# A change to a kernel

A Trainium2 kernel in raw Bass. Each change is traced through the code before it is run; then its result is given, and at the end why.

## The inputs

From the reference program:

~~~python
kernel_name = 'mk_xattn_ffn_d1_seqx_r8_da9ce2'
~~~

The reference program's inputs, by name, type and shape:

~~~text
x: float32 [16, 64, 128]
ctx_1024: float32 [16, 64, 128]
L0_xattn_igate_kernel: float32 [384, 8]
L0_xattn_igate_bias: float32 [8]
L0_xattn_fgate_kernel: float32 [384, 8]
L0_xattn_fgate_bias: float32 [8]
L0_xattn_outnorm_weight: float32 [8, 16]
L0_ffn_g1: float32 [128]
L0_ffn_be1: float32 [128]
L0_ffn_mix_w: float32 [128, 128]
L0_ffn_mix_b: float32 [128]
L0_ffn_g2: float32 [128]
L0_ffn_be2: float32 [128]
L0_ffn_router_w: float32 [128, 8]
L0_ffn_w1: float32 [8, 128, 512]
L0_ffn_b1: float32 [8, 512]
L0_ffn_w2: float32 [8, 512, 128]
L0_ffn_b2: float32 [8, 128]
~~~

## The kernel

This version passes the check below. Parts that the changes do not touch are left out, as marked.

~~~python
from contextlib import ExitStack
import concourse.bass as bass
from concourse import mybir
ALU = mybir.AluOpType
ACT = mybir.ActivationFunctionType
AX = mybir.AxisListType
F32 = mybir.dt.float32
F32R = mybir.dt.float32r
BF16 = mybir.dt.bfloat16
B, S, E, NH = 16, 64, 128, 8
DH = E // NH
NT = B * S // 128
NX, F = 8, 512
FC = F // 128
# ... lines 15 to 20 stand in the diff
        self.engine, self.sem, self.n = engine, sem, 0
    def mark(self, instruction):
        instruction.then_inc(self.sem, 1)
        self.n += 1
    def wait(self):
        self.engine.wait_ge(self.sem, self.n)
    def then(self, instruction):
        self.mark(instruction)
        self.wait()
def build(nc, x, ctx_in, ig_k, ig_b, fg_k, fg_b, onorm_w, g1, be1, mix_w, mix_b, g2, be2,
          router_w, w1, b1, w2, b2, out):
    stack = ExitStack()
    with stack:
        def sb(name, shape, dt=F32):
            return stack.enter_context(nc.sbuf_tensor(name, shape, dt))
        def sem(name):
            return stack.enter_context(nc.semaphore(name))
        ident = sb("ident", [128, 128])
# ... lines 39 to 45 left out
        head_of_row = sb("head_of_row", [128, NH, 16])
        h8 = sb("h8", [128, NH])
# ... lines 48 to 54 stand in the diff
        x1 = comb_all[:, 0].rearrange("p (j e) -> p j e", e=E)
        cx = comb_all[:, 1].rearrange("p (j e) -> p j e", e=E)
        qn = comb_all[:, 2].rearrange("p (j e) -> p j e", e=E)
        q_t = comb_all[:, 3].rearrange("p (j b t) -> p j b t", b=2, t=S)
        k_m = comb_all[:, 4:6].rearrange("p a (j g b t) -> p (a j) g b t", g=2, b=2, t=S)
# ... lines 60 to 62 left out
        wq = sb("wq", [128, 2, 16])
        wc = sb("wc", [128, 2, 16])
        gbias = sb("gbias", [128, 16])
        onw = sb("onw", [128, E])
        vecs = sb("vecs", [36, 128])
        vecs_t = sb("vecs_t", [128, 36])
        mixw = sb("mixw", [128, E])
        mixb = sb("mixb", [1, E])
        rw = sb("rw", [128, NX])
        b2s = sb("b2s", [NX, E])
# ... lines 73 to 79 stand in the diff
        lnf = sb("lnf", [128, NT, NH])
        logf = sb("logf", [128, NT, NH])
        a_tok = sb("a_tok", [128, NT * NH])
        a_hi = sb("a_hi", [128, NT * NH], F32R)
# ... lines 84 to 90 left out
        topx_hi = sb("topx_hi", [128, NH, S], F32R)
        topx_lo = sb("topx_lo", [128, NH, S], F32R)
# ... lines 93 to 129 stand in the diff
        n2 = sb("n2", [128, TOK])
        n2_hi = sb("n2_hi", [128, TOK], F32R)
# ... lines 132 to 137 left out
        part = uc[:].rearrange("p a n -> p (a n)")
        acc = usq[:].rearrange("p a n -> p (a n)")
        base_b = nrow
        fin = y0
# ... lines 142 to 146 left out
        comb_dram = nc.dram_tensor("comb_dram", (NX, TOK), F32, kind="Internal").ap()
# ... lines 148 to 166 stand in the diff
        x1v = x1.rearrange("p j (g e) -> p j g e", g=2)
        cxv = cx.rearrange("p j (g e) -> p j g e", g=2)
        x2v = x.rearrange("(jp t) s e -> jp s t e", jp=2)
        outv = out.rearrange("(jp t) s e -> jp s t e", jp=2)
        def load_raw(eng, e, slot):
            if isinstance(e, int):
                a, b = w1[e], w2[e]
            else:
                a, b = w1[bass.ds(e, 1), :, :].squeeze(0), w2[bass.ds(e, 1), :, :].squeeze(0)
            eng.dma_start(raw[:, slot, 0:F], a).then_inc(ld_raw[slot], 16)
            eng.dma_start(raw[:, slot, F:2 * F].rearrange("p (c d) -> p c d", c=FC),
                          b.rearrange("(c p) d -> p c d", p=128)).then_inc(ld_raw[slot], 16)
        @blk.sync
        def _(sp):
# ... lines 181 to 186 stand in the diff
                                 kern.rearrange("(c g r) h -> r c g h", c=3, g=2)).then_inc(s["ld_gate"], 16)
            for n, bias in ((0, fg_b), (1, ig_b)):
                sp.dma_start(gbias[:, 8 * n:8 * n + 8],
# ... lines 190 to 202 stand in the diff
            sp.wait_ge(s["comb_out"], 16)
            for half in range(2):
                sp.dma_start(comb_all[:, 4 * half:4 * half + 4, :],
                             comb_dram[4 * half:4 * half + 4, :].rearrange("(a e) t -> a e t", a=1)
                             .to_broadcast([128, 4, TOK])).then_inc(s["comb_in"], 16)
            with sp.Fori(1, NX // 2) as i:
                for slot in range(2):
# ... lines 210 to 219 stand in the diff
            k.then(pool.memset(ident[:], 0.0))
            pool.affine_select(out=ident[:], in_=ident[:], compare_op=ALU.not_equal, fill=1.0, base=0,
                               pattern=[[-1, 128]], channel_multiplier=1).then_inc(s["c_ident"], 1)
# ... lines 223 to 227 left out
            pool.tensor_tensor(eye2[:], ident[:, 0:S], ident[:, S:128], ALU.add).then_inc(s["c_small"], 1)
# ... lines 229 to 232 left out
            k.then(pool.affine_select(out=e8[:], in_=e8[:], compare_op=ALU.is_ge, fill=0.0, base=0,
                                      pattern=[[-DH, NH]], channel_multiplier=1))
            k.then(pool.affine_select(out=e8[:], in_=e8[:], compare_op=ALU.is_ge, fill=0.0, base=DH - 1,
# ... lines 236 to 246 stand in the diff
            for b in range(2):
# ... lines 248 to 252 left out
            k.then(pool.affine_select(out=v, in_=v, compare_op=ALU.is_ge, fill=0.0, base=0,
# ... lines 254 to 279 stand in the diff
                                   ).then_inc(s["p_wlo"], 1)
            w_low(0, 0)
            w_low(1, 1)
            with pool.Fori(1, NX // 2) as i:
                for slot in range(2):
# ... lines 285 to 299 stand in the diff
            pv = ps[:, 2:4, :].rearrange("p a (j b t) -> p a j b t", j=4, b=2)
            for rh in range(2):
                for b in range(2):
# ... lines 303 to 308 stand in the diff
                               ACT.Copy).then_inc(s["a_q"], 1)
            act.wait_ge(s["c_v2zero"], 2)
# ... lines 311 to 330 left out
            def decay(j):
                act.wait_ge(s["t_l"], j + 1)
# ... lines 333 to 358 stand in the diff
                n, expert = 8 * i + g, 2 * i + g // FC
                first = isinstance(i, int)
                act.wait_ge(s["t_up"], n + 1)
                src = ps[:, 2 * (g % 2):2 * (g % 2) + 2, :].rearrange("p a n -> p (a n)")
                bias = b1_now[:, g // FC % 2, g % FC:g % FC + 1]
# ... lines 364 to 381 left out
                    hidden(i, g)
# ... lines 383 to 389 stand in the diff
            m.then_inc(s["v_small"], 1)
            dve.memset(ones_row[:], 1.0).then_inc(s["v_small"], 1)
# ... lines 392 to 395 left out
            for j in range(NT):
                dve.wait_ge(s["v_stats"], j + 1)
# ... lines 398 to 405 stand in the diff
            dve.wait_ge(s["ld_gate"], 96)
            dve.tensor_tensor(wc[:], wg[:, 1], wg[:, 2], ALU.add).then_inc(s["v_wc"], 1)
# ... lines 408 to 410 left out
            dve.memset(v2[:], 0.0).then_inc(s["c_v2zero"], 1)
            dve.wait_ge(s["c_v2zero"], 1)
# ... lines 413 to 418 stand in the diff
                j = ORDER[n]
                dve.wait_ge(s["a_q"], j // 4 + 1)
                dve.wait_ge(s["c_small"], 3)
                if n >= 4:
                    dve.wait_ge(s["t_qk"], n - 3)
                for rh in range(2):
                    rows = slice(64 * rh, 64 * rh + 64)
# ... lines 426 to 438 stand in the diff
            dve.wait_ge(s["t_cs"], 1)
# ... lines 440 to 447 left out
                dve.tensor_copy(a_hi[rows, :], a_blk[rows, b]).then_inc(s["v_ahl"], 1)
# ... lines 449 to 465 left out
            dve.tensor_tensor(m_full[:], ps[:, 7, 0:64], top_a[:], ALU.add).then_inc(s["v_m"], 1)
            def weigh(j):
                dve.wait_ge(s["t_qk"], j + 1)
                dve.wait_ge(s["a_dec"], j + 1)
                if j >= 2:
                    dve.wait_ge(s["t_pv"], j - 1)
                dve.tensor_tensor(cmat[:, j % 2].rearrange("p h s -> p (h s)"), ps[:, 2 + j % 2, :],
                                  dec[:, j % 2, :], ALU.mult).then_inc(s["v_c"], 1)
            def w_high(e, slot):
                dve.tensor_scalar(b1_now[:, slot, :], vecs_t[:, bass.ds(FC * e, FC)], 1.0, None, ALU.mult
                                  ).then_inc(s["v_b1"], 1)
                dve.wait_ge(ld_raw[slot], e_loaded(e, slot))
# ... lines 478 to 514 stand in the diff
                dve.wait_ge(s["ld_onw"], 16)
                k.then(dve.tensor_tensor(attw[:, h4], att[:, h4], onw[:, None, :].to_broadcast([128, 4, E]),
# ... lines 517 to 565 stand in the diff
            dve.tensor_reduce(rsm[:, 0], logits, axis=AX.X, op=ALU.max).then_inc(s["v_rt"], 1)
# ... lines 567 to 585 left out
            def h_low(g_base, g):
                n = g_base + g
                dve.wait_ge(s["a_hi"], n + 1)
                if not (isinstance(g_base, int) and n < 4):
# ... lines 590 to 601 stand in the diff
            h_low(0, 1)
            dve.memset(acc, 0.0).then_inc(s["v_comb_e"], 1)
            dve.wait_ge(s["t_b2"], NT)
            dve.tensor_tensor(base_b[:].rearrange("p t e -> p (t e)"), ps[:, 4:6, :].rearrange("p a n -> p (a n)"),
                              base[:].rearrange("p t e -> p (t e)"), ALU.add).then_inc(s["v_base"], 1)
# ... lines 607 to 633 stand in the diff
                dve.tensor_tensor(fin[:, h4], ps[:, half, :].rearrange("p (t e) -> p t e", e=E), base_b[:, h4],
                                  ALU.add).then_inc(s["v_fin"], 1)
        @blk.tensor
        def _(pe):
            pe.wait_ge(s["c_ident"], 1)
            pe.wait_ge(s["ld_ctx"], 48)
# ... lines 640 to 663 stand in the diff
                if n >= 2:
                    pe.wait_ge(s["v_c"], n - 1)
# ... lines 666 to 682 left out
            def values(n):
                j = ORDER[n]
# ... lines 685 to 691 stand in the diff
            pe.wait_ge(s["v_logf"], 1)
            pe.wait_ge(s["c_small"], 3)
# ... lines 694 to 699 stand in the diff
            pe.wait_ge(s["a_cblk"], 2)
            pe.wait_ge(s["a_vecs"], 1)
# ... lines 702 to 704 left out
            pe.wait_ge(s["v_topx"], 2)
            pe.wait_ge(s["v_ahl"], 4)
# ... lines 707 to 712 stand in the diff
            for jp in range(2):
                pe.matmul(ps[64 * jp:64 * jp + 64, 6, 128:192], m_full[:], iv[:, jp], start=True, stop=True
                          ).then_inc(s["t_em"], 1)
            log_decay(1)
            for j in range(NT):
# ... lines 718 to 720 left out
                if j + 2 < NT:
                    scores(j + 2)
# ... lines 723 to 747 stand in the diff
# ... lines 748 to 768 left out
            def down(g_base, g):
# ... lines 770 to 775 left out
                for half in range(2):
                    o = ps[:, bank + half, :]
                    cols = slice(512 * half, 512 * half + 512)
# ... lines 779 to 785 stand in the diff
# ... lines 786 to 812 left out
            with pe.Fori(1, NX // 2 - 1) as expert_pair:
                for g in range(8):
# ... lines 815 to 822 stand in the diff
# ... lines 823 to 839 left out
~~~

## The check

Each version is built for the chip and then run in the instruction-level simulator with its race detector on. The run must end, and the outputs must be finite and agree with the reference within bounds. A version can fail by a data race, a semaphore race, a deadlock, NaN or inf, wrong values, a read of memory that it has not written, or a refusal by the build. The simulator fills memory that was never written with NaN and refuses most reads of bytes that still belong to an earlier tile.

## Change 1, to the kernel above

~~~diff
--- before.py
+++ after.py
@@ -15,6 +15,8 @@
 TOK = B * S
 NEG = -1.0e30
 LOWEST = -3.0e38
+UW = DH + 2
+T_BANK, Z_BANK = (4, 0), (5, 2)
 ORDER = [jp * (NT // 2) + jh for jh in range(NT // 2) for jp in range(2)]
 class Steps:
     def __init__(self, engine, sem):
@@ -48,7 +50,6 @@
         e8 = sb("e8", [128, NH])
         e4 = sb("e4", [128, NH // 2])
         zeros = sb("zeros", [128, S])
-        minus_half = sb("minus_half", [128, 32])
         rank = sb("rank", [128, NX])
         ones_row = sb("ones_row", [1, 128])
         comb_all = sb("comb_all", [128, NX, TOK])
@@ -73,7 +74,8 @@
         stats = sb("stats", [128, NT, 6])
         mv = sb("mv", [128, NT, 2])
         rstd = sb("rstd", [128, NT])
-        v2 = sb("v2", [128, NT, NH, 2, DH + 1])
+        vsum = sb("vsum", [128, NT, NH])
+        v2 = sb("v2", [128, NT, NH, 2, UW])
         gates = sb("gates", [128, NT, 16])
         absf = sb("absf", [128, NT, NH])
         ef = sb("ef", [128, NT, NH])
@@ -93,37 +95,36 @@
         em = sb("em", [128, 4, 2, NH])
         dec = sb("dec", [128, 2, NH * S])
         cmat = sb("cmat", [128, 2, NH, S])
+        rs_in = sb("rs_in", [128, 7, 32])
+        rs_ln = sb("rs_ln", [128, 7, 32])
+        rs_0 = sb("rs_0", [128, 7, 32])
+        rs_h = sb("rs_h", [128, 7, 32])
+        rs_t = sb("rs_t", [128, 7, 32])
+        rs_q = sb("rs_q", [128, 7, 32])
         t1 = sb("t1", [128, 2, 32])
         nrm = sb("nrm", [128, 2, 32])
         rn = sb("rn", [128, 2, 32])
-        s16 = sb("s16", [128, 2, 32])
-        mu = sb("mu", [128, 2, 32])
         uc = sb("uc", [128, 2, 4 * E])
         usq = sb("usq", [128, 2, 4 * E])
         v16 = sb("v16", [128, 2, 32])
         rn2 = sb("rn2", [128, 2, 32])
         hv = sb("hv", [128, 2, 32])
-        hve = sb("hve", [128, 2, 32])
-        hr = sb("hr", [128, 2, 32])
         hf = sb("hf", [128, 2, 32])
+        hmean = sb("hmean", [128, 2, 32])
         h_f = sb("h_f", [128, 2, TOK])
         att = h_f[:, 0].rearrange("p (t e) -> p t e", e=E)
         attw = h_f[:, 1].rearrange("p (t e) -> p t e", e=E)
         x_mid = sb("x_mid", [128, NT, E])
         st1 = sb("st1", [128, NT, 6])
         mv1 = sb("mv1", [128, NT, 2])
-        ve1 = sb("ve1", [128, NT])
-        r1 = sb("r1", [128, NT])
-        r1sq = sb("r1sq", [128, NT])
-        vn = sb("vn", [128, NT])
-        r1b = sb("r1b", [128, NT])
+        r1 = sb("r1", [128, 2, 2, 4])
+        mr1 = sb("mr1", [128, 2, 4])
         y0 = sb("y0", [128, NT, E])
         nrow = sb("nrow", [128, NT, E])
         n_t = sb("n_t", [128, TOK])
         z = sb("z", [128, NT, E])
         st2 = sb("st2", [128, NT, 6])
         mv2 = sb("mv2", [128, NT, 2])
-        ve2 = sb("ve2", [128, NT])
         r2 = sb("r2", [128, NT])
         zn = sb("zn", [128, NT, E])
         base = sb("base", [128, NT, E])
@@ -148,19 +149,19 @@
         ps = stack.enter_context(nc.psum_tensor("ps", [128, 8, 512], F32))
         names = (
             "ld_x ld_ctx ld_gate ld_x2 ld_onw ld_vecs ld_mix ld_rw ld_raw0 ld_raw1 comb_out comb_in "
-            "out_done c_pool c_ident c_identr c_pick c_masks c_v2zero c_small c_blkzero c_kzero "
+            "out_done c_pool c_newt c_ident c_identr c_pick c_masks c_v2zero c_small c_blkzero c_kzero "
             "p_rstd p_head p_ln1 p_ln2 v_wq "
-            "v_stats v_q v_logf v_chain v_gates v_absf v_a v_ahl v_scan v_topx v_m v_qd v_c v_small v_h8 v_wc "
+            "v_stats v_rs v_vsum v_newton v_mr1 v_q v_logf v_chain v_gates v_absf v_a v_ahl v_scan v_topx v_m v_qd v_c v_small v_h8 v_wc "
             "v_rn v_uc v_v16 v_mv1 v_nrow v_mv2 v_zn v_n2lo v_rt v_comb v_lo v_comb_e v_whi v_b1 p_wlo v_base v_fin "
-            "a_k a_q a_v2 a_exp a_ln a_cblk a_em a_dec a_usq a_nt a_n2 a_rexp a_combt a_h a_hi a_vecs a_id "
+            "a_k a_q a_v2 a_exp a_ln a_cblk a_em a_dec a_usq a_rs a_y0 a_nt a_n2 a_rexp a_combt a_h a_hi a_vecs a_id "
             "t_ctx t_q t_gates t_cs t_at t_ct t_em t_vecs t_l t_qk t_pv t_nrow t_z t_n2 t_router t_combt t_b2 "
             "t_up t_down t_fin"
         ).split()
         s = {n: sem(n) for n in names}
         ld_raw = [s["ld_raw0"], s["ld_raw1"]]
         def u_half(half):
-            v = ps[:, 4 + 2 * half:6 + 2 * half, 0:2 * NH * (DH + 1)]
-            return v.rearrange("p j (c d) -> p j c d", d=DH + 1)
+            v = ps[:, 4 + 2 * half:6 + 2 * half, 0:2 * NH * UW]
+            return v.rearrange("p j (c d) -> p j c d", d=UW)
         blk = (stack.enter_context(nc.Block()))
         xv = x.rearrange("(j b) s (g e) -> b s j g e", b=2, g=2)
         cv = ctx_in.rearrange("(j b) s (g e) -> b s j g e", b=2, g=2)
@@ -181,6 +182,9 @@
             sp.dma_start(x1v[0:64], xv[0]).then_inc(s["ld_x"], 16)
             for g in range(2):
                 sp.dma_start(x1v[64:128, :, 1 - g], xv[1, :, :, g]).then_inc(s["ld_x"], 16)
+            sp.dma_start(cxv[0:64], cv[0]).then_inc(s["ld_ctx"], 16)
+            for g in range(2):
+                sp.dma_start(cxv[64:128, :, 1 - g], cv[1, :, :, g]).then_inc(s["ld_ctx"], 16)
             for half in range(2):
                 for n, kern in ((0, fg_k), (1, ig_k)):
                     sp.dma_start(wg[64 * half:64 * half + 64, :, :, 8 * n:8 * n + 8],
@@ -190,13 +194,16 @@
                              bias.rearrange("(a h) -> a h", a=1).to_broadcast([128, NH])).then_inc(s["ld_gate"], 16)
             for jp in range(2):
                 sp.dma_start(x2[64 * jp:64 * jp + 64], x2v[jp]).then_inc(s["ld_x2"], 16)
+            load_raw(sp, 0, 0)
+            sp.dma_start(vecs[0:32, :], b1.rearrange("e (c f) -> (e c) f", f=128)).then_inc(s["ld_vecs"], 16)
+            for n, v in enumerate((g1, be1, g2, be2)):
+                sp.dma_start(vecs[32 + n:33 + n, :], v.rearrange("(a n) -> a n", a=1)).then_inc(s["ld_vecs"], 16)
             sp.dma_start(onw[:], onorm_w.rearrange("h d -> (h d)").rearrange("(a n) -> a n", a=1)
                          .to_broadcast([128, E])).then_inc(s["ld_onw"], 16)
             sp.dma_start(mixw[:], mix_w).then_inc(s["ld_mix"], 16)
             sp.dma_start(mixb[:], mix_b.rearrange("(a n) -> a n", a=1)).then_inc(s["ld_mix"], 16)
             sp.dma_start(rw[:], router_w).then_inc(s["ld_rw"], 16)
             sp.dma_start(b2s[:], b2).then_inc(s["ld_rw"], 16)
-            load_raw(sp, 0, 0)
             load_raw(sp, 1, 1)
             sp.wait_ge(s["a_combt"], 2)
             sp.dma_start(comb_dram, comb_t[:]).then_inc(s["comb_out"], 16)
@@ -210,10 +217,12 @@
                     sp.wait_ge(s["v_whi"], 2 * i + slot - 1)
                     sp.wait_ge(s["p_wlo"], 2 * i + slot - 1)
                     load_raw(sp, 2 * i + slot, slot)
-            sp.wait_ge(s["v_fin"], 2)
-            for jp in range(2):
-                sp.dma_start(outv[jp], fin[64 * jp:64 * jp + 64]).then_inc(s["out_done"], 16)
-            sp.wait_ge(s["out_done"], 32)
+            for half in range(2):
+                h4 = slice(4 * half, 4 * half + 4)
+                sp.wait_ge(s["v_fin"], half + 1)
+                for jp in range(2):
+                    sp.dma_start(outv[jp, :, h4], fin[64 * jp:64 * jp + 64, h4]).then_inc(s["out_done"], 16)
+            sp.wait_ge(s["out_done"], 64)
         @blk.gpsimd
         def _(pool):
             k = Steps(pool, s["c_pool"])
@@ -236,11 +245,6 @@
                                       pattern=[[DH, NH]], channel_multiplier=-1))
             k.then(pool.tensor_scalar(e8[:], e8[:], DH ** -0.5, None, ALU.mult))
             pool.tensor_tensor(e4[:], e8[:, 0:4], e8[:, 4:8], ALU.add).then_inc(s["c_small"], 1)
-            pool.wait_ge(s["v_stats"], 2 * NT)
-            pool.wait_ge(s["v_small"], 4)
-            k.then(pool.tensor_scalar(rstd[:], mv[:, :, 1], 1e-5, None, ALU.add))
-            pool.tensor_tensor(rstd[:], rstd[:], minus_half[:, 0:NT], ALU.pow).then_inc(s["p_rstd"], 1)
-            pool.wait_ge(s["p_rstd"], 1)
             pool.affine_select(out=head_of_row[:], in_=head_of_row[:], compare_op=ALU.is_equal, fill=0.0, base=0,
                                pattern=[[-1, NH], [-NH, 16]], channel_multiplier=1).then_inc(s["c_masks"], 1)
             pool.wait_ge(s["c_masks"], 1)
@@ -254,26 +258,6 @@
                                       pattern=[[-NH, NT], [-64, 2], [0, S]], channel_multiplier=1))
             pool.affine_select(out=v, in_=v, compare_op=ALU.is_ge, fill=0.0, base=NH - 1,
                                pattern=[[NH, NT], [64, 2], [0, S]], channel_multiplier=-1).then_inc(s["c_pick"], 1)
-            for half in range(2):
-                pool.wait_ge(s["v_rn"], half + 1)
-                k.then(pool.tensor_tensor(rn2[:, half], rn[:, half], rn[:, half], ALU.mult))
-                pool.wait_ge(s["v_v16"], half + 1)
-                k.then(pool.tensor_tensor(hv[:, half], v16[:, half], rn2[:, half], ALU.mult))
-                k.then(pool.tensor_scalar(hve[:, half], hv[:, half], 1.0 / DH, 1e-6, ALU.mult, ALU.add))
-                k.then(pool.tensor_tensor(hr[:, half], hve[:, half], minus_half[:], ALU.pow))
-                pool.tensor_tensor(hf[:, half], hr[:, half], rn[:, half], ALU.mult).then_inc(s["p_head"], 1)
-                h4 = slice(4 * half, 4 * half + 4)
-                pool.wait_ge(s["v_mv1"], 8 * (half + 1))
-                k.then(pool.tensor_scalar(ve1[:, h4], mv1[:, h4, 1], 1e-5, None, ALU.add))
-                pool.tensor_tensor(r1[:, h4], ve1[:, h4], minus_half[:, 0:4], ALU.pow).then_inc(s["p_ln1"], 1)
-                pool.wait_ge(s["p_ln1"], 2 * half + 1)
-                k.then(pool.tensor_tensor(r1sq[:, h4], r1[:, h4], r1[:, h4], ALU.mult))
-                k.then(pool.tensor_tensor(vn[:, h4], mv1[:, h4, 1], r1sq[:, h4], ALU.mult))
-                k.then(pool.tensor_scalar(vn[:, h4], vn[:, h4], 1e-5, None, ALU.add))
-                pool.tensor_tensor(r1b[:, h4], vn[:, h4], minus_half[:, 0:4], ALU.pow).then_inc(s["p_ln1"], 1)
-                pool.wait_ge(s["v_mv2"], 8 * (half + 1))
-                k.then(pool.tensor_scalar(ve2[:, h4], mv2[:, h4, 1], 1e-5, None, ALU.add))
-                pool.tensor_tensor(r2[:, h4], ve2[:, h4], minus_half[:, 0:4], ALU.pow).then_inc(s["p_ln2"], 1)
             def w_low(e, slot):
                 pool.wait_ge(s["v_whi"], e + 1)
                 pool.tensor_tensor(w_lo[:, slot, :], raw[:, slot, :], w_hi[:, slot, :].bitcast(F32), ALU.subtract
@@ -285,15 +269,15 @@
                     w_low(2 * i + slot, slot)
         @blk.scalar
         def _(act):
-            act.dma_start(cxv[0:64], cv[0]).then_inc(s["ld_ctx"], 16)
-            for g in range(2):
-                act.dma_start(cxv[64:128, :, 1 - g], cv[1, :, :, g]).then_inc(s["ld_ctx"], 16)
-            act.dma_start(vecs[0:32, :], b1.rearrange("e (c f) -> (e c) f", f=128)).then_inc(s["ld_vecs"], 16)
-            for n, v in enumerate((g1, be1, g2, be2)):
-                act.dma_start(vecs[32 + n:33 + n, :], v.rearrange("(a n) -> a n", a=1)).then_inc(s["ld_vecs"], 16)
+            act.preload_act_table_set("natural_log_exp_and_others")
             act.wait_ge(s["c_ident"], 1)
             act.activation(ident_r[:], ident[:], ACT.Copy).then_inc(s["a_id"], 1)
             act.activation(ident_bf[:], ident[:], ACT.Copy).then_inc(s["a_id"], 1)
+            def rsqrt_guess(u, k, n):
+                act.wait_ge(s["v_rs"], k)
+                act.activation(rs_ln[:, u, 0:n], rs_in[:, u, 0:n], ACT.Ln).then_inc(s["a_rs"], 1)
+                act.wait_ge(s["a_rs"], 2 * k - 1)
+                act.activation(rs_0[:, u, 0:n], rs_ln[:, u, 0:n], ACT.Exp, scale=-0.5).then_inc(s["a_rs"], 1)
             act.wait_ge(s["t_ctx"], NT)
             act.wait_ge(s["c_kzero"], 1)
             kv = k_m.rearrange("p (a j) g b t -> p a j g b t", a=2)
@@ -303,6 +287,7 @@
                     for a in range(2):
                         act.activation(kv[64 * rh:64 * rh + 64, a, :, rh ^ b, b, :],
                                        pv[64 * rh:64 * rh + 64, a, :, b, :], ACT.Copy).then_inc(s["a_k"], 1)
+            rsqrt_guess(0, 1, NT)
             for a in range(2):
                 act.wait_ge(s["t_q"], 4 * (a + 1))
                 act.activation(q_t[:, 4 * a:4 * a + 4].rearrange("p j b t -> p (j b t)"), ps[:, a, :],
@@ -333,26 +318,43 @@
                 if j >= 2:
                     act.wait_ge(s["v_c"], j - 1)
                 act.activation(dec[:, j % 2, :], ps[:, j % 2, :], ACT.Exp).then_inc(s["a_dec"], 1)
-            for j in range(NT):
-                decay(j)
-                if j == 0:
+            def centred_squares(half):
+                act.wait_ge(s["v_uc"], half + 1)
+                act.activation(usq[:, half, :], uc[:, half, :], ACT.Square).then_inc(s["a_usq"], 1)
+            def first_norm(half):
+                act.wait_ge(s["v_mr1"], half + 1)
+                for i in range(4):
+                    act.activation(y0[:, 4 * half + i], x_mid[:, 4 * half + i], ACT.Identity,
+                                   bias=mr1[:, half, i:i + 1], scale=r1[:, half, 0, i:i + 1]).then_inc(s["a_y0"], 1)
+            def affine_t(half, out, col, sem_t, sem_a):
+                act.wait_ge(sem_t, 4 * (half + 1))
+                act.activation(out[:, 512 * half:512 * half + 512], ps[:, T_BANK[half], :], ACT.Identity,
+                               bias=vecs_t[:, col + 1:col + 2], scale=vecs_t[:, col:col + 1]).then_inc(sem_a, 1)
+            for n in range(NT):
+                decay(n)
+                if n == 0:
                     act.wait_ge(s["t_em"], 2)
                     act.activation(em[:].rearrange("p jh b h -> p b jh h"),
                                    ps[:, 6, 128:192].rearrange("p (b jh h) -> p b jh h", b=2, h=NH),
                                    ACT.Exp, scale=-1.0).then_inc(s["a_em"], 1)
-            for half in range(2):
-                act.wait_ge(s["v_uc"], half + 1)
-                act.activation(usq[:, half, :], uc[:, half, :], ACT.Square).then_inc(s["a_usq"], 1)
-                cols = slice(512 * half, 512 * half + 512)
-                act.wait_ge(s["t_nrow"], 4 * (half + 1))
-                act.wait_ge(s["a_vecs"], 1)
-                act.activation(n_t[:, cols], ps[:, half, :], ACT.Identity, bias=vecs_t[:, 33:34],
-                               scale=vecs_t[:, 32:33]).then_inc(s["a_nt"], 1)
-                act.wait_ge(s["t_n2"], 4 * (half + 1))
-                act.activation(n2[:, cols], ps[:, half, :], ACT.Identity, bias=vecs_t[:, 35:36],
-                               scale=vecs_t[:, 34:35]).then_inc(s["a_n2"], 1)
-                act.activation(n2_hi[:, cols], ps[:, half, :], ACT.Identity, bias=vecs_t[:, 35:36],
-                               scale=vecs_t[:, 34:35]).then_inc(s["a_n2"], 1)
+                if n == 5:
+                    centred_squares(0)
+                if n == 6:
+                    rsqrt_guess(1, 2, 32)
+            rsqrt_guess(3, 3, 8)
+            first_norm(0)
+            centred_squares(1)
+            affine_t(0, n_t, 32, s["t_nrow"], s["a_nt"])
+            rsqrt_guess(2, 4, 32)
+            rsqrt_guess(5, 5, 4)
+            rsqrt_guess(4, 6, 8)
+            first_norm(1)
+            affine_t(0, n2, 34, s["t_n2"], s["a_n2"])
+            affine_t(0, n2_hi, 34, s["t_n2"], s["a_n2"])
+            affine_t(1, n_t, 32, s["t_nrow"], s["a_nt"])
+            rsqrt_guess(6, 7, 4)
+            affine_t(1, n2, 34, s["t_n2"], s["a_n2"])
+            affine_t(1, n2_hi, 34, s["t_n2"], s["a_n2"])
             act.wait_ge(s["v_rt"], 2)
             act.activation(rt[:, 1], rt[:, 0], ACT.Exp).then_inc(s["a_rexp"], 1)
             def hidden(i, g):
@@ -383,7 +385,6 @@
         @blk.vector
         def _(dve):
             k = Steps(dve, s["v_chain"])
-            dve.memset(minus_half[:], -0.5).then_inc(s["v_small"], 1)
             dve.memset(zeros[:], 0.0).then_inc(s["v_small"], 1)
             for e in range(NX):
                 m = dve.memset(rank[:, e:e + 1], float(NX - e))
@@ -398,8 +399,25 @@
                 dve.bn_aggr(mv[:, j], stats[:, j]).then_inc(s["v_stats"], 1)
             dve.memset(a_blk[:], 0.0).then_inc(s["c_blkzero"], 1)
             dve.memset(c_blk[:], 0.0).then_inc(s["c_blkzero"], 1)
+            def rsqrt_begin(u, n, mark=True):
+                k.mark(dve.tensor_scalar(rs_h[:, u, 0:n], rs_in[:, u, 0:n], -0.5, None, ALU.mult))
+            def rsqrt_end(u, n, guess, dst, times=None):
+                dve.wait_ge(s["a_rs"], 2 * guess)
+                r0 = rs_0[:, u, 0:n]
+                k.mark(dve.tensor_tensor(rs_t[:, u, 0:n], r0, r0, ALU.mult))
+                if times is not None:
+                    k.mark(dve.tensor_tensor(rs_q[:, u, 0:n], r0, times, ALU.mult))
+                    r0 = rs_q[:, u, 0:n]
+                k.wait()
+                k.then(dve.tensor_tensor(rs_h[:, u, 0:n], rs_t[:, u, 0:n], rs_h[:, u, 0:n], ALU.mult))
+                dve.scalar_tensor_tensor(out=dst, in0=rs_h[:, u, 0:n], scalar=1.5, in1=r0, op0=ALU.add,
+                                         op1=ALU.mult).then_inc(s["v_newton"], 1)
             dve.wait_ge(s["v_stats"], 2 * NT)
-            dve.wait_ge(s["p_rstd"], 1)
+            dve.tensor_scalar(rs_in[:, 0, 0:NT], mv[:, :, 1], 1e-5, None, ALU.add).then_inc(s["v_rs"], 1)
+            dve.wait_ge(s["v_rs"], 1)
+            rsqrt_begin(0, NT)
+            rsqrt_end(0, NT, 1, rstd[:])
+            dve.wait_ge(s["v_newton"], 1)
             for j in range(NT):
                 dve.tensor_scalar(qn[:, j], x1[:, j], mv[:, j, 0:1], rstd[:, j:j + 1], ALU.subtract, ALU.mult
                                   ).then_inc(s["v_q"], 1)
@@ -413,6 +431,15 @@
             for b in range(2):
                 m = dve.memset(v2[64 * b:64 * b + 64, :, :, b, DH:DH + 1], 1.0)
             m.then_inc(s["c_v2zero"], 1)
+            dve.wait_ge(s["ld_ctx"], 48)
+            dve.tensor_reduce(vsum[:].rearrange("p j h -> p (j h)"), cx.rearrange("p j (h d) -> p (j h) d", d=DH),
+                              axis=AX.X, op=ALU.add).then_inc(s["v_vsum"], 1)
+            dve.wait_ge(s["v_vsum"], 1)
+            dve.tensor_scalar(v2[0:64, :, :, 0, DH + 1], vsum[0:64], 1.0 / DH, None, ALU.mult
+                              ).then_inc(s["v_vsum"], 1)
+            for g in range(2):
+                dve.tensor_scalar(v2[64:128, :, 4 * g:4 * g + 4, 1, DH + 1], vsum[64:128, :, 4 - 4 * g:8 - 4 * g],
+                                  1.0 / DH, None, ALU.mult).then_inc(s["v_vsum"], 1)
             dve.wait_ge(s["c_masks"], 3)
             dve.tensor_reduce(h8[:], head_of_row[:], axis=AX.X, op=ALU.add).then_inc(s["v_h8"], 1)
             def q_diag(n):
@@ -426,13 +453,14 @@
                     for g in range(2):
                         dve.tensor_tensor(qd[rows, n % 4, g], q_t[rows, j, rh ^ g, None, :].to_broadcast([64, 4, S]),
                                           e4[rows, :, None].to_broadcast([64, 4, S]), ALU.mult).then_inc(s["v_qd"], 1)
+            q_diag(0)
+            q_diag(1)
             dve.wait_ge(s["t_gates"], NT)
             dve.tensor_tensor(gates[:], ps[:, 4, 0:128].rearrange("p (j g) -> p j g", g=16),
                               gbias[:, None, :].to_broadcast([128, NT, 16]), ALU.add).then_inc(s["v_gates"], 1)
             dve.wait_ge(s["v_gates"], 1)
             dve.scalar_tensor_tensor(out=absf[:], in0=gates[:, :, 0:8], scalar=-1.0, in1=gates[:, :, 0:8],
                                      op0=ALU.mult, op1=ALU.max).then_inc(s["v_absf"], 1)
-            q_diag(0)
             dve.wait_ge(s["a_ln"], 1)
             dve.scalar_tensor_tensor(out=logf[:], in0=gates[:, :, 0:8], scalar=0.0, in1=lnf[:], op0=ALU.min,
                                      op1=ALU.subtract).then_inc(s["v_logf"], 1)
@@ -478,37 +506,39 @@
                 dve.tensor_scalar(w_hi[:, slot, :], raw[:, slot, :], 1.0, None, ALU.mult).then_inc(s["v_whi"], 1)
             def e_loaded(e, slot):
                 return (e - slot) * 16 + 32
-            q_diag(1)
-            for j in range(NT):
-                weigh(j)
-                if j + 2 < NT:
-                    q_diag(j + 2)
-            dve.wait_ge(s["a_vecs"], 1)
-            w_high(0, 0)
-            w_high(1, 1)
-            def heads(half):
+            def heads_centre(half):
                 u = u_half(half)
                 sums = u[:, :, :, DH]
                 v = lambda t: t[:, half].rearrange("p (j c) -> p j c", j=2)
                 dve.wait_ge(s["t_pv"], 4 * (half + 1))
                 dve.wait_ge(s["a_em"], 1)
                 emv = em[:, 2 * half:2 * half + 2].rearrange("p j b h -> p j (b h)")
+                k.mark(dve.tensor_copy(v(hmean), u[:, :, :, DH + 1]))
                 k.then(dve.scalar_tensor_tensor(out=v(t1), in0=sums, scalar=-1.0, in1=emv,
                                                 op0=ALU.mult, op1=ALU.max))
-                k.then(dve.tensor_tensor(v(nrm), sums, v(t1), ALU.max))
+                k.mark(dve.tensor_tensor(v(nrm), sums, v(t1), ALU.max))
+                ucv = uc[:, half].rearrange("p (j c d) -> p j c d", j=2, d=DH)
+                dve.tensor_tensor(ucv, u[:, :, :, 0:DH], v(hmean)[:, :, :, None].to_broadcast([128, 2, 16, DH]),
+                                  ALU.subtract).then_inc(s["v_uc"], 1)
+                k.wait()
                 k.then(dve.tensor_scalar(nrm[:, half], nrm[:, half], 1e-6, None, ALU.add))
-                dve.reciprocal(rn[:, half], nrm[:, half]).then_inc(s["v_rn"], 1)
-                k.then(dve.tensor_reduce(v(s16), u[:, :, :, 0:DH], axis=AX.X, op=ALU.add))
-                k.then(dve.tensor_scalar(mu[:, half], s16[:, half], 1.0 / DH, None, ALU.mult))
-                ucv = uc[:, half].rearrange("p (j c d) -> p j c d", j=2, d=DH)
-                dve.tensor_tensor(ucv, u[:, :, :, 0:DH], v(mu)[:, :, :, None].to_broadcast([128, 2, 16, DH]),
-                                  ALU.subtract).then_inc(s["v_uc"], 1)
+                k.then(dve.reciprocal(rn[:, half], nrm[:, half]))
+                k.mark(dve.tensor_tensor(rn2[:, half], rn[:, half], rn[:, half], ALU.mult))
+            def heads_norm(half, guess):
+                u = 1 + half
                 dve.wait_ge(s["v_uc"], half + 1)
                 dve.wait_ge(s["a_usq"], half + 1)
-                dve.tensor_reduce(v16[:, half], usq[:, half].rearrange("p (c d) -> p c d", d=DH), axis=AX.X,
-                                  op=ALU.add).then_inc(s["v_v16"], 1)
+                k.then(dve.tensor_reduce(v16[:, half], usq[:, half].rearrange("p (c d) -> p c d", d=DH), axis=AX.X,
+                                         op=ALU.add))
+                k.then(dve.tensor_tensor(hv[:, half], v16[:, half], rn2[:, half], ALU.mult))
+                dve.tensor_scalar(rs_in[:, u, :], hv[:, half], 1.0 / DH, 1e-6, ALU.mult, ALU.add
+                                  ).then_inc(s["v_rs"], 1)
+                dve.wait_ge(s["v_rs"], guess)
+                rsqrt_begin(u, 32)
+            def heads_out(half, guess):
                 h4 = slice(4 * half, 4 * half + 4)
-                dve.wait_ge(s["p_head"], half + 1)
+                rsqrt_end(1 + half, 32, guess, hf[:, half], rn[:, half])
+                dve.wait_ge(s["v_newton"], guess)
                 k.then(dve.tensor_tensor(att[:, h4].rearrange("p t (h d) -> p (t h) d", d=DH),
                                          uc[:, half].rearrange("p (c d) -> p c d", d=DH),
                                          hf[:, half, :, None].to_broadcast([128, 32, DH]), ALU.mult))
@@ -517,49 +547,87 @@
                                          ALU.mult))
                 dve.wait_ge(s["ld_x2"], 32)
                 k.then(dve.tensor_tensor(x_mid[:, h4], attw[:, h4], x2[:, h4], ALU.add))
+            def tile_stats(half, st, out, src, sem_v):
                 for t in range(4 * half, 4 * half + 4):
-                    dve.bn_stats(st1[:, t], x_mid[:, t]).then_inc(s["v_mv1"], 1)
+                    dve.bn_stats(st[:, t], src[:, t]).then_inc(sem_v, 1)
                 for i, t in enumerate(range(4 * half, 4 * half + 4)):
-                    dve.wait_ge(s["v_mv1"], 8 * half + i + 1)
-                    dve.bn_aggr(mv1[:, t], st1[:, t]).then_inc(s["v_mv1"], 1)
-            def norms(half):
-                dve.wait_ge(s["v_mv1"], 8 * (half + 1))
-                dve.wait_ge(s["p_ln1"], 2 * half + 1)
-                tiles = range(4 * half, 4 * half + 4)
-                for t in tiles:
-                    k.mark(dve.tensor_scalar(y0[:, t], x_mid[:, t], mv1[:, t, 0:1], r1[:, t:t + 1],
-                                             ALU.subtract, ALU.mult))
+                    dve.wait_ge(sem_v, 8 * half + i + 1)
+                    dve.bn_aggr(out[:, t], st[:, t]).then_inc(sem_v, 1)
+                dve.wait_ge(sem_v, 8 * half + 8)
+            def norms_stats(half, guess):
+                h4, u = slice(4 * half, 4 * half + 4), 3 + half
+                tile_stats(half, st1, mv1, x_mid, s["v_mv1"])
+                k.mark(dve.tensor_scalar(rs_in[:, u, 0:4], mv1[:, h4, 1], 1e-5, None, ALU.add))
                 k.wait()
-                dve.wait_ge(s["p_ln1"], 2 * half + 2)
-                for t in tiles:
-                    dve.tensor_scalar(nrow[:, t], y0[:, t], r1b[:, t:t + 1], None, ALU.mult
-                                      ).then_inc(s["v_nrow"], 1)
-            def mixed(half):
+                dve.tensor_scalar(rs_in[:, u, 4:8], mv1[:, h4, 1], 1.0 + 1e-5, 1e-10, ALU.mult, ALU.add
+                                  ).then_inc(s["v_rs"], 1)
+                dve.wait_ge(s["v_rs"], guess)
+                rsqrt_begin(u, 8)
+            def norms_out(half, guess):
+                rsqrt_end(3 + half, 8, guess, r1[:, half].rearrange("p a t -> p (a t)"))
+                dve.wait_ge(s["v_newton"], guess)
+                for i in range(4):
+                    t = 4 * half + i
+                    dve.tensor_scalar(nrow[:, t], x_mid[:, t], mv1[:, t, 0:1], r1[:, half, 1, i:i + 1],
+                                      ALU.subtract, ALU.mult).then_inc(s["v_nrow"], 1)
+                dve.scalar_tensor_tensor(out=mr1[:, half], in0=mv1[:, 4 * half:4 * half + 4, 0], scalar=-1.0,
+                                         in1=r1[:, half, 0], op0=ALU.mult, op1=ALU.mult).then_inc(s["v_mr1"], 1)
+            def mixed_stats(half, guess):
+                h4, u = slice(4 * half, 4 * half + 4), 5 + half
+                dve.wait_ge(s["t_z"], 4 * (half + 1))
+                dve.wait_ge(s["a_y0"], 4 * (half + 1))
+                k.then(dve.tensor_tensor(z[:, h4], ps[:, Z_BANK[half], :].rearrange("p (t e) -> p t e", e=E),
+                                         y0[:, h4], ALU.add))
+                tile_stats(half, st2, mv2, z, s["v_mv2"])
+                dve.tensor_scalar(rs_in[:, u, 0:4], mv2[:, h4, 1], 1e-5, None, ALU.add).then_inc(s["v_rs"], 1)
+                dve.wait_ge(s["v_rs"], guess)
+                rsqrt_begin(u, 4)
+            def mixed_out(half, guess):
                 h4 = slice(4 * half, 4 * half + 4)
-                dve.wait_ge(s["t_z"], 4 * (half + 1))
-                k.then(dve.tensor_tensor(z[:, h4], ps[:, 2 + half, :].rearrange("p (t e) -> p t e", e=E), y0[:, h4],
-                                         ALU.add))
-                for t in range(4 * half, 4 * half + 4):
-                    dve.bn_stats(st2[:, t], z[:, t]).then_inc(s["v_mv2"], 1)
-                for i, t in enumerate(range(4 * half, 4 * half + 4)):
-                    dve.wait_ge(s["v_mv2"], 8 * half + i + 1)
-                    dve.bn_aggr(mv2[:, t], st2[:, t]).then_inc(s["v_mv2"], 1)
-                k.mark(dve.tensor_tensor(base[:, h4], z[:, h4], x_mid[:, h4], ALU.add))
-                dve.wait_ge(s["v_mv2"], 8 * (half + 1))
-                dve.wait_ge(s["p_ln2"], half + 1)
+                rsqrt_end(5 + half, 4, guess, r2[:, h4])
+                dve.wait_ge(s["v_newton"], guess)
                 for t in range(4 * half, 4 * half + 4):
                     dve.tensor_scalar(zn[:, t], z[:, t], mv2[:, t, 0:1], r2[:, t:t + 1],
                                       ALU.subtract, ALU.mult).then_inc(s["v_zn"], 1)
+                k.mark(dve.tensor_tensor(base[:, h4], z[:, h4], x_mid[:, h4], ALU.add))
             def low_n2(half):
                 cols = slice(512 * half, 512 * half + 512)
                 dve.wait_ge(s["a_n2"], 2 * (half + 1))
                 dve.tensor_tensor(n2_lo[:, cols], n2[:, cols], n2_hi[:, cols].bitcast(F32), ALU.subtract
                                   ).then_inc(s["v_n2lo"], 1)
-            for half in range(2):
-                heads(half)
-                norms(half)
-                mixed(half)
-                low_n2(half)
+            q_diag(2)
+            weigh(0)
+            q_diag(3)
+            weigh(1)
+            q_diag(4)
+            weigh(2)
+            q_diag(5)
+            weigh(3)
+            q_diag(6)
+            weigh(4)
+            q_diag(7)
+            heads_centre(0)
+            weigh(5)
+            heads_norm(0, 2)
+            weigh(6)
+            heads_out(0, 2)
+            weigh(7)
+            norms_stats(0, 3)
+            norms_out(0, 3)
+            heads_centre(1)
+            heads_norm(1, 4)
+            mixed_stats(0, 5)
+            heads_out(1, 4)
+            norms_stats(1, 6)
+            mixed_out(0, 5)
+            norms_out(1, 6)
+            low_n2(0)
+            dve.wait_ge(s["a_vecs"], 1)
+            w_high(0, 0)
+            mixed_stats(1, 7)
+            mixed_out(1, 7)
+            low_n2(1)
+            w_high(1, 1)
             logits = ps[:, 6, 0:64].rearrange("p (t e) -> p t e", e=NX)
             wide = lambda n: rsm[:, n, :, None].to_broadcast([128, NT, NX])
             dve.wait_ge(s["t_router"], NT)
@@ -590,12 +658,13 @@
                     dve.wait_ge(s["t_down"], n - 3)
                 dve.tensor_tensor(h_lo[:, g % 4, :], h_f[:, g % 2, :], h_hi[:, g % 4, :].bitcast(F32),
                                   ALU.subtract).then_inc(s["v_lo"], 1)
-            def combine(e, slot):
+            def weigh_y(e, slot, halves=slice(0, 2)):
                 bank = 6 - 2 * slot
                 dve.wait_ge(s["t_down"], 4 * e + 4)
                 dve.wait_ge(s["v_comb_e"], 2 * e + 1)
                 dve.tensor_tensor(part, ps[:, bank:bank + 2, :].rearrange("p a n -> p (a n)"),
                                   comb_all[:, bass.ds(e, 1), :].squeeze(1), ALU.mult).then_inc(s["v_comb_e"], 1)
+            def add_y(e):
                 dve.wait_ge(s["v_comb_e"], 2 * e + 2)
                 dve.tensor_tensor(acc, part, acc, ALU.add).then_inc(s["v_comb_e"], 1)
             h_low(0, 0)
@@ -607,27 +676,42 @@
             for g in range(2, 5):
                 h_low(0, g)
             dve.wait_ge(s["comb_in"], 32)
-            combine(0, 0)
+            weigh_y(0, 0)
+            h_low(0, 5)
+            add_y(0)
             w_high(2, 0)
-            for g in range(5, 8):
-                h_low(0, g)
+            h_low(0, 6)
+            h_low(0, 7)
             with dve.Fori(1, NX // 2 - 1) as i:
                 for u in range(2):
                     h_low(8 * i, 4 * u)
-                    combine(2 * i + u - 1, 1 - u)
+                    weigh_y(2 * i + u - 1, 1 - u)
+                    h_low(8 * i, 4 * u + 1)
+                    add_y(2 * i + u - 1)
                     w_high(2 * i + u + 1, 1 - u)
-                    for g in range(1, 4):
-                        h_low(8 * i, 4 * u + g)
+                    h_low(8 * i, 4 * u + 2)
+                    h_low(8 * i, 4 * u + 3)
             last = NX - 2
             h_low(4 * last, 0)
-            combine(last - 1, 1)
+            weigh_y(last - 1, 1)
+            h_low(4 * last, 1)
+            add_y(last - 1)
             w_high(last + 1, 1)
-            for g in range(1, 5):
+            for g in range(2, 5):
                 h_low(4 * last, g)
-            combine(last, 0)
-            for g in range(5, 8):
-                h_low(4 * last, g)
-            combine(last + 1, 1)
+            weigh_y(last, 0)
+            h_low(4 * last, 5)
+            add_y(last)
+            h_low(4 * last, 6)
+            h_low(4 * last, 7)
+            dve.wait_ge(s["v_comb_e"], 2 * NX - 1)
+            for half in range(2):
+                cols = slice(512 * half, 512 * half + 512)
+                dve.wait_ge(s["t_down"], 4 * NX + half)
+                dve.tensor_tensor(part[:, cols], ps[:, 4 + half, :], comb_all[:, NX - 1, cols], ALU.mult
+                                  ).then_inc(s["v_comb_e"], 1)
+                dve.wait_ge(s["v_comb_e"], 2 * NX + 2 * half)
+                dve.tensor_tensor(acc[:, cols], part[:, cols], acc[:, cols], ALU.add).then_inc(s["v_comb_e"], 1)
             for half in range(2):
                 dve.wait_ge(s["t_fin"], 4 * (half + 1))
                 h4 = slice(4 * half, 4 * half + 4)
@@ -640,24 +724,25 @@
             for j in range(NT):
                 pe.transpose(ps[:, 2 + j // 4, 128 * (j % 4):128 * (j % 4) + 128], cx[:, j], ident[:]
                              ).then_inc(s["t_ctx"], 1)
+            def gate_cols(j):
+                return ps[:, 4, 16 * j:16 * j + 16]
+            pe.wait_ge(s["a_k"], 8)
+            pe.wait_ge(s["v_wc"], 1)
+            for j in range(NT):
+                for g in range(2):
+                    pe.matmul(gate_cols(j), k_m[:, j, g].rearrange("p b t -> p (b t)"), wc[:, g],
+                              start=(j + g == 0), stop=True, skip_group_check=True)
             for j in range(NT):
                 pe.wait_ge(s["v_q"], j + 1)
                 pe.transpose(ps[:, j // 4, 128 * (j % 4):128 * (j % 4) + 128], qn[:, j], ident[:]
                              ).then_inc(s["t_q"], 1)
-            pe.wait_ge(s["a_k"], 8)
-            pe.wait_ge(s["v_wc"], 1)
             pe.wait_ge(s["v_wq"], 3)
             for j in range(NT):
                 pe.wait_ge(s["a_q"], j // 4 + 1)
-                o = ps[:, 4, 16 * j:16 * j + 16]
-                for g in range(2):
-                    pe.matmul(o, k_m[:, j, g].rearrange("p b t -> p (b t)"), wc[:, g], start=(g == 0), stop=(g == 1))
                 for b in range(2):
-                    m = pe.matmul(o[64 * b:64 * b + 64], q_t[:, j, b], wq[:, b], start=False, stop=True,
+                    m = pe.matmul(gate_cols(j)[64 * b:64 * b + 64], q_t[:, j, b], wq[:, b], start=False, stop=True,
                                   skip_group_check=True)
                 m.then_inc(s["t_gates"], 1)
-            pe.wait_ge(s["ld_vecs"], 80)
-            pe.transpose(ps[:, 7, 256:292], vecs[:], ident[0:36, 0:36]).then_inc(s["t_vecs"], 1)
             def scores(n):
                 j = ORDER[n]
                 pe.wait_ge(s["v_qd"], 4 * (n + 1))
@@ -685,7 +770,7 @@
                 jp, jh = j // 4, j % 4
                 pe.wait_ge(s["v_c"], n + 1)
                 for h in range(NH):
-                    o = ps[64 * jp:64 * jp + 64, 4 + jh, 0:2 * NH * (DH + 1)].rearrange(
+                    o = ps[64 * jp:64 * jp + 64, 4 + jh, 0:2 * NH * UW].rearrange(
                         "p (b h d) -> p b h d", b=2, h=NH)[:, :, h, :]
                     m = pe.matmul(o, cmat[:, n % 2, h], v2[:, j, h], start=True, stop=True)
                 m.then_inc(s["t_pv"], 1)
@@ -694,6 +779,8 @@
             pe.matmul(ps[:, 5, 0:64], tri[:], logf[:].rearrange("p j h -> p (j h)"), start=True, stop=True
                       ).then_inc(s["t_cs"], 1)
             scores(0)
+            pe.wait_ge(s["ld_vecs"], 80)
+            pe.transpose(ps[:, 7, 256:292], vecs[:], ident[0:36, 0:36]).then_inc(s["t_vecs"], 1)
             pe.wait_ge(s["v_a"], 2)
             pe.matmul(ps[:, 6, 0:64], a_blk[:].rearrange("p b c -> p (b c)"), eye2[:], start=True, stop=True
                       ).then_inc(s["t_at"], 1)
@@ -707,6 +794,7 @@
             pe.wait_ge(s["a_id"], 3)
             pe.wait_ge(s["c_masks"], 3)
             pe.wait_ge(s["a_v2"], 3)
+            pe.wait_ge(s["v_vsum"], 4)
             log_decay(0)
             pe.wait_ge(s["v_m"], 1)
             iv = ident[:].rearrange("p (b jp jh h) -> p jp b jh h", b=2, jh=4, jp=2)
@@ -723,25 +811,28 @@
                     log_decay(j + 2)
             def token_tile(t):
                 return slice(128 * (t % 4), 128 * (t % 4) + 128)
-            for half in range(2):
-                tiles = range(4 * half, 4 * half + 4)
-                if half == 0:
-                    pe.wait_ge(s["a_dec"], NT)
-                for t in tiles:
-                    pe.wait_ge(s["v_nrow"], t + 1)
-                    pe.transpose(ps[:, half, token_tile(t)], nrow[:, t], ident[:]).then_inc(s["t_nrow"], 1)
+            def transpose_tiles(half, src, sem_v, sem_t):
+                for t in range(4 * half, 4 * half + 4):
+                    pe.wait_ge(sem_v, t + 1)
+                    pe.transpose(ps[:, T_BANK[half], token_tile(t)], src[:, t], ident[:]).then_inc(sem_t, 1)
+            def mix(half):
                 pe.wait_ge(s["a_nt"], half + 1)
-                pe.wait_ge(s["ld_mix"], 32)
-                pe.wait_ge(s["v_c"], NT)
-                for t in tiles:
-                    o = ps[:, 2 + half, token_tile(t)]
+                for t in range(4 * half, 4 * half + 4):
+                    o = ps[:, Z_BANK[half], token_tile(t)]
                     nt_tile = n_t[:, 128 * t:128 * t + 128]
                     pe.matmul(o, nt_tile, mixw[:], start=True, stop=False)
                     pe.matmul(o, nt_tile, ident[:], start=False, stop=False)
                     pe.matmul(o, ones_row[:], mixb[:], start=False, stop=True).then_inc(s["t_z"], 1)
-                for t in tiles:
-                    pe.wait_ge(s["v_zn"], t + 1)
-                    pe.transpose(ps[:, half, token_tile(t)], zn[:, t], ident[:]).then_inc(s["t_n2"], 1)
+            pe.wait_ge(s["v_uc"], 1)
+            pe.wait_ge(s["ld_mix"], 32)
+            transpose_tiles(0, nrow, s["v_nrow"], s["t_nrow"])
+            mix(0)
+            pe.wait_ge(s["a_dec"], NT)
+            pe.wait_ge(s["v_c"], NT)
+            transpose_tiles(0, zn, s["v_zn"], s["t_n2"])
+            transpose_tiles(1, nrow, s["v_nrow"], s["t_nrow"])
+            mix(1)
+            transpose_tiles(1, zn, s["v_zn"], s["t_n2"])
             pe.wait_ge(s["ld_rw"], 32)
             pe.wait_ge(s["a_n2"], 4)
             pe.wait_ge(s["v_uc"], 2)
@@ -779,7 +870,8 @@
                     pe.matmul(o, hi, h_hi[:, g % 4, cols], start=(c == 0), stop=False)
                     pe.matmul(o, lo, h_hi[:, g % 4, cols], start=False, stop=False)
                     m = pe.matmul(o, hi, h_lo[:, g % 4, cols], start=False, stop=(c == FC - 1))
-                m.then_inc(s["t_down"], 1)
+                    if half or (isinstance(n, int) and n == NX * FC - 1):
+                        m.then_inc(s["t_down"], 1)
             pe.wait_ge(s["v_n2lo"], 2)
             up(0, 0)
             up(0, 1)
@@ -815,8 +907,8 @@
                     turn(8 * expert_pair, g)
             for g in range(8):
                 turn(NX * FC - 8, g)
-            pe.wait_ge(s["v_comb_e"], 2 * NX + 1)
             for t in range(NT):
+                pe.wait_ge(s["v_comb_e"], 2 * NX + 1 + 2 * (t // 4))
                 pe.transpose(ps[:, t // 4, token_tile(t)], acc[:, 128 * t:128 * t + 128], ident[:]
                              ).then_inc(s["t_fin"], 1)
 INPUTS = ["x", "ctx_1024", "L0_xattn_igate_kernel", "L0_xattn_igate_bias", "L0_xattn_fgate_kernel",
~~~

### Trace

1. Hunks in order.
- Constants: UW=18 (DH=16), T_BANK=(4,0), Z_BANK=(5,2).
- Buffers: minus_half, s16, mu, hve, hr, ve1, r1sq, vn, r1b and ve2 go. rs_* [128,7,32], vsum, hmean and mr1 arrive; v2 widens to 18; r1 changes shape.
- Semaphores v_rs, v_vsum, v_newton, v_mr1, a_rs, a_y0 and c_newt are new.
- SP: ctx and vecs DMAs move here; load_raw(0,0) is earlier; output goes out in halves, four DMAs.
- Pool: all pow work goes.
- ACT: table preload, rsqrt_guess, first_norm, affine_t, new order.
- DVE: Newton steps, mean column, interleaved weigh/heads/norms, split combine, halved tail.
- PE: gate matmuls split, vecs transpose moved, new banks, extra t_down increment, final waits 17 and 19.

2. Is the width legal? 2*NH*UW = 288 columns, under 512. Bank 7 columns 256:292 hold the vecs transpose, and values now reach column 288. `pe.wait_ge(s["a_vecs"], 1)` stands before any values call, so ACT's copy is done.

3. The mean column. v2 is zeroed, then `dve.wait_ge(s["c_v2zero"], 1)`, so the DH+1 writes follow the memset. For rows 64:128 cx is stored with halves swapped (`1 - g`); g=0 takes vsum 4:8 for heads 0:4, g=1 takes 0:4 for heads 4:8, which is right. v_vsum counts 1+1+2=4, and PE waits for 4 before log_decay(0), hence before values. The matmul then gives the weighted mean of v, equal to the mean of u. The value matches the removed reduction.

4. Gate accumulation. Only (j=0,g=0) has start=True. The Trainium skill's PSUM page says such a matmul clears the bits of the whole bank on the quadrants written, and a later one without it overwrites where bits are clear and adds where set. Output has 128 partitions, so all of bank 4 is cleared. j=1,g=0 overwrites columns 16:32, g=1 adds, and the q matmuls add. Per-j starts would also leave finished data intact but would clear bits the delayed q matmuls need; the single start avoids that.

5. Early order. PE waits a_k 8 and v_wc before the q transposes. ACT gives a_k after t_ctx, then rsqrt_guess(0,1), needing v_rs 1 from DVE. DVE needs a_rs 2, writes rstd, v_newton 1, qn, then v_wc. DVE never waits on t_q there, so no cycle.

6. Newton numbering. DVE v_rs order: initial 1, heads_norm(0) 2, norms_stats(0) 3, heads_norm(1) 4, mixed_stats(0) 5, norms_stats(1) 6, mixed_stats(1) 7. ACT guesses use rows 0,1,3,2,5,4,6 with k 1..7: the same rows. Ends run as heads_out(0,2), norms_out(0,3), heads_out(1,4), mixed_out(0,5), norms_out(1,6), mixed_out(1,7); v_newton counts match. (1.5 - 0.5·x·r²)·r is correct. For nrow, rsqrt(v(1+e)+e²) equals the old product, with 1e-10 = e².

7. Does the interleave hang? q_diag(j+2) always precedes weigh(j). q_diag(7) needs t_qk 4, scores(3) needing v_c 2: available. heads_centre(0) needs t_pv 4, so v_c 4, given by weigh(3). ACT's centred_squares(0) follows decay(5), which needs v_c 4; weigh(5) needs that decay, already issued. heads_norm(0) precedes weigh(6), and rsqrt_guess(1,2) follows decay(6), which needs v_c 5. decay(7) needs v_c 6, given by weigh(5).

8. Later chain. first_norm(0) needs v_mr1 1; centred_squares(1) needs heads_centre(1), which follows. affine_t(0,n_t) gives a_nt 1, mix(0) t_z 4, mixed_stats(0). Guesses 4, 5, 6 come next, first_norm(1) after norms_out(1), then n2 half 0 from t_n2 4, which frees low_n2(0). mixed_stats(1) needs t_z 8 and a_y0 8, both earlier on ACT and PE. It drains.

9. Banks. nrow(0) enters bank 4 after v_uc 1; the earlier nrm read is also covered, since v_nrow comes after `k.wait()`. zn(0) reuses bank 4 after mix(0) waited a_nt 1. Bank 0 and bank 2 follow a_dec 8 and v_c 8. zn(1) overwrites bank 0 after mix(1) waited a_nt 2. Router and up follow a_n2 4.

10. The removed `act.wait_ge(s["a_vecs"], 1)`: does affine_t read vecs_t too early on the same engine? PE waits a_vecs before log_decay(0), and ACT's decay waits t_l. Ordered transitively.

11. Pool removals: head_of_row formerly followed the p_rstd wait. Its initial fill is in left-out lines; the printed e8 chain waits through `k.then`. v_small now ends at 3; the printed wait for 4 is removed, others are not shown.

12. The moved vecs transpose now follows v_logf and scores(0). ACT's wait for t_vecs is left out; if it preceded ACT's Ln it would cycle, but no printed line says so.

13. base moved after zn. base_b reads it after t_b2. low_n2(1) follows base on DVE, whose page calls it strict FIFO, and v_n2lo and v_rt chains follow; also later waits on newer DVE increments cover it.

14. Expert tail. `m.then_inc` is now inside the half loop: half 1 always, half 0 only for n=31. t_down is 31 after n=30, 32 after half 0, 33 after half 1. DVE waits 32 and 33, reading banks 4 and 5, never the one PE writes. v_comb_e: e=6 ends at 15; then 16, 17, 18, 19; PE waits 17 and 19. A middle trip, i=2,u=0: weigh_y(3) waits 7, add_y waits 8, as before. h_low(8i,1) belongs to expert 2i, whose w_high came in the previous trip.

15. Output: four DMAs give 64, each after v_fin half+1. Mean 4-slices match `outv[jp, :, h4]`.

16. SBUF grows by 5376 bytes of rs_* and a little for vsum, v2 and hmean, against small removals; the total cannot be formed from the printed lines.

17. Weighing: no printed line yields a fault. The riskiest new access is PE overwriting bank 4 with nrow(0) after DVE's reads, closed by `pe.wait_ge(s["v_uc"], 1)` with v_nrow. Residual risk is a hang through unseen t_vecs or v_small waits. The forecast is a pass.

Verdict before the run: it passes the check (chance of passing: 75 in 100).

### Result

The version passed the check.

## Why change 1 passed

A near version failed with a data race:

~~~text
PsumBankConflict: PSUM bank conflict (core 0): PE WRITE(ps) and the earlier DVE READ(ps) both use PSUM bank 4, partitions 0-31, and nothing orders them: the earlier instruction is DVE instruction #306 and engine PE is only synchronized with DVE instructions through #305.
Prior Instruction I-1051 : DVE TensorTensor wait:S[t_down]>=31 out=[dt.float32@uc_set:[[1024, 128], [1, 512]]] in=[dt.float32@ps_set+2048:[[4096, 128], [1, 512]], dt.float32@comb_all_set+7168:[[8192, 128], [1, 512]]] op=AluOpType.mult  update:S[v_comb_e]++1
[cut]
~~~

From that version to this one:

~~~diff
--- before.py
+++ after.py
@@ -708,5 +708,5 @@
             for half in range(2):
                 cols = slice(512 * half, 512 * half + 512)
-                dve.wait_ge(s["t_down"], 4 * NX - 1 + half)
+                dve.wait_ge(s["t_down"], 4 * NX + half)
                 dve.tensor_tensor(part[:, cols], ps[:, 4 + half, :], comb_all[:, NX - 1, cols], ALU.mult
                                   ).then_inc(s["v_comb_e"], 1)
~~~

The place that the near version broke is the last expert's tail, which this change splits in two. `down` now increments `t_down` after half 1, and also after half 0 when `n == NX * FC - 1`, that is n = 31. The count is therefore 31 after n = 30, 32 after bank 4's last matmul and 33 after bank 5's.

The line `dve.wait_ge(s["t_down"], 4 * NX + half)` waits for 32 and then 33. Each read follows the last PE write to its own bank, and while DVE reads bank 4 PE can only be writing bank 5.

The near version waited for `4 * NX - 1 + half`, 31 for half 0, which says only that n = 30 is finished. Its message names that read: `wait:S[t_down]>=31`, input at `ps_set+2048` (2048 / 512 = bank 4) and `comb_all_set+7168` (7 * 1024, expert 7). PE's write to bank 4, from the code n = 31's half 0, was unordered against it.

The deciding rule is in the message: both use one bank and partitions, and nothing orders them. The Trainium skill's PSUM page says the same per bank and quadrant, and that the chip raises an error rather than stalling. By the counts, the early read could also miss the last chunk's sum (not run).

The trace in hindsight. The forecast was right. Step 14 decided it: its counts 31, 32, 33 for `t_down` and 16 to 19 for `v_comb_e` recount correctly. The near version has the same counts but waits one too low on `t_down`; its `v_comb_e` waits are unchanged. Step 17 named another access, bank 4's reuse by nrow(0), as the riskiest; that closes as stated.

One detail is false: step 13 says that DVE's page calls its queue strict FIFO, but the PSUM and TensorE pages say that and the VectorE page does not.

Step 13 leans on strict FIFO, but the skill's VectorE page says that the DRAIN after each op does not make a same-engine read-after-write safe between two consecutive ops without a semaphore; it also says that one op in between removes the stale read, and here `low_n2(1)` and others stand in between. Its other reason, later waits on newer DVE increments, rests partly on left-out lines. Steps 11 and 12 rest on left-out lines, and step 16 on a total that could not be formed. The pass settles all of these for the checker, though not for the chip.

To carry over. When a completion increment is split so that a consumer can start on one PSUM bank early, recount the semaphore from the first producer, and check that each wait's value is reached only after the last write to the bank it guards.
